# A change to a kernel

A Trainium2 kernel in raw Bass. Each change is traced through the code before it is run; then its result is given, and at the end why.

## The inputs

From the reference program:

~~~python
kernel_name = 'mk_gnn_preln_d1_gnn_r8_af5081'
_drawn_inputs = setup_inputs
def setup_inputs(seed: int=0):
    np.random.seed(seed)
    _w = jnp.asarray
    def _rec_inputs():
        import jax
        import jax.numpy as jnp
        _gk = jax.random.key(seed)
        x = -0.000202 + 1 * jax.random.normal(jax.random.fold_in(_gk, 1), (12500, 128), jnp.float32)
        src = jax.random.randint(jax.random.fold_in(_gk, 2), (200000,), 0, 12500, jnp.int32)
        dst = jax.random.randint(jax.random.fold_in(_gk, 3), (200000,), 0, 12500, jnp.int32)
        _o = jnp.argsort(dst, stable=True)
        src = src[_o]
        dst = dst[_o]
        return (x, src, dst)
    x, src, dst = _rec_inputs()
    def _L0_gnn_setup():
        import jax, jax.numpy as jnp
        import numpy as np
        N, E, F, H, L = (6250, 75000, 128, 128, 5)
        key = jax.random.key(seed)
        ks = jax.random.split(key, 16)
        s = 1.0 / np.sqrt(H)
        u = lambda k, shape: jax.random.uniform(k, shape, jnp.float32, -s, s)
        return {'x': jax.random.normal(ks[0], (N, F), jnp.float32), 'edge_index': jax.random.randint(ks[1], (2, E), 0, N, jnp.int64), 'enc_w1': u(ks[2], (H, F)), 'enc_b1': u(ks[3], (H,)), 'enc_w2': u(ks[4], (H, H)), 'enc_b2': u(ks[5], (H,)), 'conv_w': u(ks[6], (L, H, H)), 'gru_wih': u(ks[7], (3 * H, H)), 'gru_whh': u(ks[8], (3 * H, H)), 'gru_bih': u(ks[9], (3 * H,)), 'gru_bhh': u(ks[10], (3 * H,)), 'dec_w1': u(ks[11], (H, H)), 'dec_b1': u(ks[12], (H,)), 'dec_w2': u(ks[13], (F, H)), 'dec_b2': u(ks[14], (F,))}
    _L0_gnn_all = _L0_gnn_setup()
    _L0_gnn_in = {k: v for k, v in _L0_gnn_all.items() if k in ('enc_w1', 'enc_b1', 'enc_w2', 'enc_b2', 'conv_w', 'gru_wih', 'gru_whh', 'gru_bih', 'gru_bhh', 'dec_w1', 'dec_b1', 'dec_w2', 'dec_b2')}
    del _L0_gnn_all
    return {'x': x, 'src': src, 'dst': dst, 'L0_gnn_enc_w1': _L0_gnn_in['enc_w1'], 'L0_gnn_enc_b1': _L0_gnn_in['enc_b1'], 'L0_gnn_enc_w2': _L0_gnn_in['enc_w2'], 'L0_gnn_enc_b2': _L0_gnn_in['enc_b2'], 'L0_gnn_conv_w': _L0_gnn_in['conv_w'], 'L0_gnn_gru_wih': _L0_gnn_in['gru_wih'], 'L0_gnn_gru_whh': _L0_gnn_in['gru_whh'], 'L0_gnn_gru_bih': _L0_gnn_in['gru_bih'], 'L0_gnn_gru_bhh': _L0_gnn_in['gru_bhh'], 'L0_gnn_dec_w1': _L0_gnn_in['dec_w1'], 'L0_gnn_dec_b1': _L0_gnn_in['dec_b1'], 'L0_gnn_dec_w2': _L0_gnn_in['dec_w2'], 'L0_gnn_dec_b2': _L0_gnn_in['dec_b2']}
def setup_inputs(seed=0):
    import zlib
    import numpy as np
    out = dict(_drawn_inputs(seed))
    spreads = {}
    factors = {'L0_gnn_enc_w1': 3.444,
     'L0_gnn_enc_b1': 5.835,
     'L0_gnn_enc_w2': 3.867,
     'L0_gnn_enc_b2': 9.198,
     'L0_gnn_conv_w': 4.2,
     'L0_gnn_gru_wih': 2.715,
     'L0_gnn_gru_whh': 21.298,
     'L0_gnn_gru_bih': 200.0,
     'L0_gnn_gru_bhh': 200.0,
     'L0_gnn_dec_b1': 8.0,
     'L0_gnn_dec_b2': 4.985}
    for name, (base, spread) in spreads.items():
        noise = np.random.default_rng([zlib.crc32(name.encode()), seed]).standard_normal(out[name].shape)
        drawn = base * np.exp(spread * noise) if base else spread * noise
        out[name] = jnp.asarray(drawn.astype(out[name].dtype))
    for name, factor in factors.items():
        out[name] = (out[name] * factor).astype(out[name].dtype)
    return out
~~~

## The kernel

This version passes the check below. Parts that the changes do not touch are left out, as marked.

~~~python
from contextlib import ExitStack
import concourse.bass as bass
from concourse import mybir
P = 128
F32 = mybir.dt.float32
F32R = mybir.dt.float32r
BF16 = mybir.dt.bfloat16
FP16 = mybir.dt.float16
U8 = mybir.dt.uint8
U16 = mybir.dt.uint16
I16 = mybir.dt.int16
I32 = mybir.dt.int32
ALU = mybir.AluOpType
ACT = mybir.ActivationFunctionType
AX_X = mybir.AxisListType.X
N_NODES = 12500
N_EDGES = 200000
LAYERS = 5
H = 128
EPS = 1e-5
X_PARTS = 4
CHUNK = 512
J = CHUNK // P
CHUNKS = -(-N_NODES // CHUNK)
LAST = CHUNKS - 1
LAST_J = -(-(N_NODES - LAST * CHUNK) // P)
NODES_PAD = LAST * CHUNK + LAST_J * P
BLOCKS = NODES_PAD // P
TILES = -(-N_EDGES // P)
GT = 8
GROUPS = -(-TILES // GT)
GROUP_NODES = NODES_PAD // GROUPS
TILE_NODES = GROUP_NODES // GT
MARGIN = 64
ROWS = P
SHIFTS = 2 * MARGIN
PLACE = 2 * H
STEPS = CHUNK // GROUP_NODES
ITER_TILES = STEPS * GT
TAIL_GROUPS = GROUPS - LAST * STEPS
SLOTS = 4
TILE_COLS = CHUNKS * ITER_TILES
GROUP_COLS = CHUNKS * STEPS
SUM_COLS = CHUNK - MARGIN + SHIFTS + ROWS
DENSE_CHUNKS = 14
FIRST_DENSE = 11
PIECE = 7
PIECES = BLOCKS // PIECE
UNITS = ((0, 4), (4, 7))
STRIP_UNITS = PIECES * len(UNITS)
RING_UNITS = 2 * len(UNITS)
PORTIONS = PIECES // 2
PORTION = 2 * PIECE
AHEAD, FRONT, LIGHT = 6, 12, 7
FIRST_BUILT, FIRST_STRIP, FIRST_PORTION = 6, 9, 0
SUB = 4
SUBS = DENSE_CHUNKS * CHUNK // SUB
SET = 4
SET_NODES = SET * SUB
CHUNK_SETS = CHUNK // SET_NODES
SETS = DENSE_CHUNKS * CHUNK_SETS
EIGHTH = 64
EIGHTHS = CHUNK // EIGHTH
HALF = EIGHTH // 2
EIGHTH_SETS = EIGHTH // SET_NODES
ALL_EIGHTHS = DENSE_CHUNKS * EIGHTHS
ROW = PIECE * EIGHTH
SET_BANKS = SET // 2
SET_COLS = CHUNK // 2
G_LAST = 7
HOTS = 2
KEYS = BLOCKS * SUB // 2
KEY_SETS = CHUNK // SUB
GRAIN = 16
WIN_ROWS = N_EDGES // GRAIN + 8
FIRST_COLS = -(-TILE_COLS // P)
KEY_TILES = 3 * DENSE_CHUNKS
KEY_BANKS = -(-KEY_TILES // J)
def cuts(n, parts):
    return [(n * i + parts - 1) // parts for i in range(parts + 1)]
X_AT = cuts(LAST, X_PARTS)
assert GROUP_NODES * GROUPS == NODES_PAD and GROUPS % SLOTS == 0 and STEPS == 2 * SLOTS and TAIL_GROUPS == SLOTS
assert PLACE + ROWS + ROWS // 2 <= CHUNK and 2 * (SUM_COLS - CHUNK) <= CHUNK
assert MARGIN <= GROUP_NODES and TILE_NODES * GT == GROUP_NODES and FIRST_DENSE < DENSE_CHUNKS
assert PIECE * PIECES == BLOCKS and PIECES % 2 == 0 and KEYS <= SET_COLS and KEYS < 2048 and 2 * DENSE_CHUNKS % J == 0
assert LAST % (2 * X_PARTS) == 0 and ALL_EIGHTHS % 2 == 0 and SET == 4
W_FOLD, W_HH, W_ENC1, W_ENC2, W_DEC1, W_DEC2 = 0, 3, 7, 8, 10, 11
W_CONV = (9, 6, 12, 13, 14)
W_BLOCKS = 15
W_LATER = 7
B_ENC1, B_ENC2, B_IH, B_HH, B_DEC1 = 0, 1, 2, 5, 8
B_COLS = 9
R, Z, N = 0, 1, 2
DUMP_ROWS = P
G_STEPS = 11
N_LOADS = 4
N_EDGE_LOADS = 4
N_CONSTS = 13
N_FLAGS = 5
def tiles_of(c, s):
    return min(GT, TILES - (c * STEPS + s) * GT) if isinstance(c, int) else GT
def in_turn(a, b):
    n = len(a) + len(b)
    both = [(len(a) and (2 * i + 1) * n / len(a), True, x) for i, x in enumerate(a)]
    both += [(len(b) and (2 * i + 1) * n / len(b), False, x) for i, x in enumerate(b)]
    return [(first, x) for _, first, x in sorted(both)]
def in_stages(*stages, between=None):
    for number in range(CHUNKS + len(stages) - 1):
        for s in reversed(range(len(stages))):
            chunk = number - s
            if stages[s] and 0 <= chunk <= LAST:
                stages[s](chunk, LAST_J if chunk == LAST else J)
        if between:
            between(number)
def wait(engine, semaphore, value):
    if not isinstance(value, int) or value > 0:
        engine.wait_ge(semaphore, value)
class Stage:
    def __init__(self, layer):
        self.layer = layer
        self.first = layer == 0
        self.dense = FIRST_DENSE if self.first else DENSE_CHUNKS
        self.c0 = self.dense
        self.gathered_chunks = LAST - self.dense
        self.steps = GROUPS - self.dense * STEPS
        self.n_pieces = self.dense * PIECES
        self.end = self.steps - LIGHT
        first, end = (self.c0 - 1, STEPS - 1), (LAST, TAIL_GROUPS - 1)
        self.groups = [divmod(g, STEPS) for g in range(first[0] * STEPS + first[1], end[0] * STEPS + end[1] + 1)]
        self.halves = 2 * (end[0] + 1) - (2 * first[0] + first[1] // SLOTS)
        self.staged = end[0] + 1 - first[0]
        self.moves = LAST - self.c0
        self.old_loads = (CHUNKS, 0) if self.first else (self.dense + 1, self.gathered_chunks)
        earlier = [Stage(n) for n in range(layer)]
        self.v = layer * CHUNKS
        self.group = sum(len(e.groups) for e in earlier) - (first[0] * STEPS + first[1])
        self.half = sum(e.halves for e in earlier) - (2 * first[0] + first[1] // SLOTS)
        self.iteration = sum(e.staged for e in earlier) - first[0]
        self.moved = sum(e.moves for e in earlier)
        self.move0 = self.moved - self.c0
        self.carry0 = self.iteration + first[0] - layer - self.c0 + 1
        self.strips = sum(e.dense for e in earlier)
        self.old = [sum(e.old_loads[i] for e in earlier) for i in range(2)]
        self.tiles_before = [sum(tiles_of(c, s) for e in earlier for c, s in e.groups if s % SLOTS == slot) for slot in range(SLOTS)]
        self.spread_gru()
    def sets_to(self, step):
        if step < FIRST_BUILT:
            return -(-CHUNK_SETS * (step + 1) // FIRST_BUILT)
        return min(SETS, CHUNK_SETS - (CHUNK_SETS - SETS) * (step + 1 - FIRST_BUILT) // (self.end - FIRST_BUILT))
    def units_to(self, step):
        all_units = self.dense * STRIP_UNITS
        return max(0, min(all_units, -(-all_units * (step + 1 - FIRST_STRIP) // (self.end - FIRST_STRIP))))
    def widened_to(self, step):
        if step < FIRST_STRIP - 1:
            return 0
        return min(self.dense * STRIP_UNITS, self.units_to(step) + len(UNITS))
    def pieces_to(self, step):
        if step >= self.end:
            return self.n_pieces + (0 if self.layer == LAYERS - 1 else min(AHEAD, step + 1 - self.end))
        if self.first:
            return self.units_to(step) // len(UNITS)
        return FRONT - (FRONT - self.n_pieces) * (step + 1) // self.end
    def pieces_at(self, step):
        before = AHEAD if step < 0 else self.pieces_to(step - 1)
        return [divmod(m, PIECES) for m in range(before, self.pieces_to(step))]
    def strip_end(self, i):
        return next(t for t in range(-1, self.steps) if self.pieces_to(t) >= (i + 1) * PIECES)
    def spread_gru(self):
        ready = [(self.strip_end(i) + 2, i) for i in range(self.dense)]
        ready += [((d + 1) * STEPS + (2 if d < self.gathered_chunks - 1 else 1), self.dense + d) for d in range(self.gathered_chunks)]
        self.gru_at, at = {}, -3
        for step, chunk in sorted(ready) + [(self.steps, LAST)]:
            at = self.gru_at[chunk] = max(step, at + 3)
        self.order = sorted(self.gru_at, key=lambda chunk: self.gru_at[chunk])
        for i in range(self.dense - 1):
            assert self.gru_at[i] + 1 <= self.strip_end(i + 1)
        assert self.gru_at[LAST - 1] + 3 == self.gru_at[LAST] == self.steps
    def active(self, step):
        return [(chunk, step - self.gru_at[chunk] + 1) for chunk in self.order if 1 <= step - self.gru_at[chunk] + 1 <= G_LAST]
    def gathered(self, c, s):
        if not isinstance(c, int):
            at = self.c0 + 1
            return c * (2 * 16 * GT) + (self.gathered(at, s) - at * 2 * 16 * GT)
        slot = s % SLOTS
        return 16 * (self.tiles_before[slot] + sum(tiles_of(*g) for g in self.groups if g <= (c, s) and g[1] % SLOTS == slot))
    def bank_of(self, i):
        return i % 2 if 0 < self.layer < LAYERS - 1 else 0
    def bank_free(self, i):
        if i == 0:
            return self.strips - (self.layer > 1)
        return self.strips + i - (0 < self.layer < LAYERS - 1)
    def agg_bank(self, s):
        return 0 if self.first else s % 2
    def number_of(self, chunk):
        return self.order.index(chunk)
    def late_portions(self):
        return list(range((self.dense - 1) * J // PORTION, (self.dense * J - 1) // PORTION + 1))
    def piece(self, i, p):
        if not self.first and isinstance(i, int) and i == 0:
            late = Stage(self.layer - 1).late_portions() + [PORTIONS - 1]
            order = [portion for portion in range(PORTIONS) if portion not in late] + late
            return 2 * order[p // 2] + p % 2
        return p
    def unit(self, i, p, u):
        return (i + self.strips) * STRIP_UNITS + (p * len(UNITS) + u)
    def pieces_loaded(self, i, p):
        return (i + self.strips) * (16 * PIECES // 2) + 16 * (p // 2 + 1)
    def old_loaded(self, d, kind):
        return d * 16 + 16 * (self.old[kind] + 1)
def gnn(nc, x, src, dst, dst_next, firsts, group_firsts, dst_rows, windows, weights, biases, dec_b2, out):
    table = [nc.dram_tensor(f"table{i}", (NODES_PAD, 2 * H), F32, kind="Internal").ap() for i in range(2)]
    folded = nc.dram_tensor("folded", (LAYERS, P, 3 * H), F32, kind="Internal").ap()
    states = nc.dram_tensor("states", (CHUNKS, P, CHUNK), F32, kind="Internal").ap()
    adjacency = nc.dram_tensor("adjacency", (DENSE_CHUNKS, P, PIECES, EIGHTHS * ROW), U8, kind="Internal").ap()
    keys = nc.dram_tensor("keys", (P, 3 * SUBS), F32, kind="Internal").ap()
    sums = nc.dram_tensor("sums", (NODES_PAD + DUMP_ROWS, H), F32, kind="Internal").ap()
    def chunk_rows(rows, c, j):
        if j == J:
            return rows[0:LAST * CHUNK, :].rearrange("(c j p) f -> c p j f", p=P, j=J)[c, :, :, :]
        return rows[LAST * CHUNK:NODES_PAD, :].rearrange("(j p) f -> p j f", p=P)
    def by_tile(tile, j, f=H):
        return tile[:, 0:j * f].rearrange("p (j f) -> p j f", f=f)
    ctx = ExitStack()
    with ctx:
        def sb(name, shape, dt=F32):
            return ctx.enter_context(nc.sbuf_tensor(name, shape, dt))
        def ps(name):
            return ctx.enter_context(nc.psum_tensor(name, [P, CHUNK], F32))
        def sem(name):
            return ctx.enter_context(nc.semaphore(name))
        w = sb("w", [P, W_BLOCKS * H])
        b = sb("b", [P, B_COLS])
        b_rz = sb("b_rz", [P, 2])
        b2_all = sb("b2_all", [P, H])
        ones_all = sb("ones_all", [P, P])
        ones_bf = sb("ones_bf", [P, 1], BF16)
        identity = sb("identity", [P, P])
        src_all = sb("src_all", [P, TILE_COLS], I16)
        dst_rel = sb("dst_rel", [P, TILE_COLS], BF16)
        numbers = sb("numbers", [P, ROWS], BF16)
        starts = sb("starts", [P, GROUP_COLS], I32)
        flags = sb("flags", [P, N_FLAGS])
        n_outside = sb("n_outside", [1, 1], I32)
        src_stage = sb("src_stage", [P, ITER_TILES], I32)
        dst_stage = sb("dst_stage", [P, ITER_TILES])
        rows = sb("rows", [P, H])
        running = sb("running", [P, SUM_COLS])
        chunk_sum = sb("chunk_sum", [P, CHUNK])
        strip_sum = sb("strip_sum", [P, CHUNK])
        h_old = [sb("h_old0", [P, CHUNK]), sb("h_old1", [P, CHUNK])]
        gate_r = sb("gate_r", [P, CHUNK])
        gate_z = sb("gate_z", [P, CHUNK])
        gate_n = sb("gate_n", [P, CHUNK])
        diff = sb("diff", [P, CHUNK])
        h_new = sb("h_new", [P, CHUNK])
        pre_n = gate_r
        table_stage = sb("table_stage", [P, J * 2 * H])
        by_half = table_stage[:, :].bitcast(F32R).rearrange("p (j i f) -> p j i f", i=2, f=H)
        first_states = [h_new, chunk_sum]
        relu_h, decT = gate_n, diff
        out_stage = table_stage[:, 0:CHUNK]
        x_stage = table_stage[:, CHUNK:2 * CHUNK]
        x_norm, xT, encT = gate_r, gate_z, gate_n
        early_room = ExitStack()
        room = early_room.enter_context(nc.sbuf_tensor("room", [P, ROOM + HOT_ROOM], F32))
        early_room.close()
        parts = sb("parts", [P, BLOCKS, 2, H], F32R)
        counts = sb("counts", [P, 2, PIECE, CHUNK], F32R)
        raw = sb("raw", [P, 2, EIGHTHS, ROW], U8)
        messages = sb("messages", [P, SLOTS, GT, 2, H], F32R)
        selection = sb("selection", [P, 2, GT, ROWS], F32R)
        taken = [0]
        def carve(elements, dt=F32, size=4):
            at = taken[0]
            taken[0] += (elements * size + 3) // 4
            assert taken[0] <= ROOM
            piece = room[:, at:taken[0]]
            return piece if dt is F32 else piece.bitcast(dt)
        first_room = carve(NODES_PAD + DUMP_ROWS)
        x_rows = first_room[:, 0:NODES_PAD]
        zeros = first_room
        dst_f = carve(TILE_COLS)
        stats = carve(BLOCKS * 6).rearrange("p (k s) -> p k s", s=6)
        mean, rstd, ln_a, ln_b = (carve(BLOCKS) for _ in range(4))
        first_i = carve(FIRST_COLS, I32)
        first_f = carve(FIRST_COLS)
        limit_i = carve(DENSE_CHUNKS, I32)
        limit = carve(DENSE_CHUNKS)
        tile_f = carve(DENSE_CHUNKS)
        tile_i = carve(DENSE_CHUNKS, I32)
        start_f = carve(DENSE_CHUNKS)
        start_i = carve(DENSE_CHUNKS, I32)
        grain_i = carve(DENSE_CHUNKS, I32)
        b2_row = carve(H)[0:1, :]
        lower = carve(P)
        dump_i = carve(1, I32)
        dump = carve(1)
        tile_src = carve(1, I32)
        tile_dst = carve(1)
        tile_row = carve(1)
        tile_dup = carve(1)
        tile_index = carve(1, I32)
        tile_diag, tile_equal, tile_before, tile_messages, tile_sums = (carve(P) for _ in range(5))
        tile_halves = carve(2 * H)
        sum_rows = carve(CHUNK)
        cols_i = carve(ROWS, I32)
        group_firsts_i = carve(GROUP_COLS, I32)
        group_first = carve(GROUP_COLS)
        bases_i = carve(GROUP_COLS, I32)
        assert taken[0] <= BUILD_ROOM
        taken[0] = BUILD_ROOM
        edge_keys = carve(3 * SUBS)
        first_stages = [table_stage[:, :], carve(J * 2 * H)]
        assert taken[0] <= BLOCKS * 2 * H
        taken[0] = BLOCKS * 2 * H
        second = taken[0] + PIECE * CHUNK
        eighth_words = BLOCKS * EIGHTH // 4
        eighth_counts = room[:, second:second + 2 * eighth_words].bitcast(U16).rearrange("p (u k d) -> p u k d", u=2, d=HALF)
        eighth_rows = room[:, second:second + 2 * eighth_words].bitcast(U8).rearrange("p (u n e) -> p u n e", u=2, n=PIECES)
        keys_at = second + 2 * eighth_words
        chunk_keys = [room[:, keys_at:keys_at + 3 * KEY_SETS], h_old[1][:, 0:3 * KEY_SETS]]
        assert keys_at + 3 * KEY_SETS <= second + PIECE * CHUNK
        hot_words, low_words = SET * KEYS // 2, SET * P // 2
        w_later = w[:, W_LATER * H:W_BLOCKS * H]
        key_rooms = [room[:, ROOM:ROOM + hot_words], w_later[:, 0:hot_words]]
        low_rooms = [room[:, ROOM + hot_words:ROOM + HOT_ROOM], w_later[:, hot_words:hot_words + low_words]]
        key_hot = [r.bitcast(BF16).rearrange("p (t k) -> p t k", t=SET) for r in key_rooms]
        low_hot = [r.bitcast(BF16).rearrange("p (t k) -> p t k", t=SET) for r in low_rooms]
        key_cols = w_later[:, hot_words + low_words:hot_words + low_words + KEYS // 2].bitcast(FP16)
        assert hot_words + low_words + KEYS // 2 <= (W_BLOCKS - W_LATER) * H and 3 * KEY_SETS <= CHUNK
        t_low = carve(SUBS)
        start = t_low[:, 0:GROUP_COLS]
        dst_next_all_room = carve(max(TILE_COLS, SUBS), I32)
        dst_next_all = dst_next_all_room[:, 0:TILE_COLS]
        t_key = dst_next_all_room[:, 0:SUBS].bitcast(F32)
        limits_i = carve(SUBS, I32)
        t_in = limits_i.bitcast(F32)
        dst_i_room = carve(max(TILE_COLS, SUBS), I32)
        dst_i = dst_i_room[:, 0:TILE_COLS]
        src_i = carve(TILE_COLS, I32)
        limits = carve(SUBS)
        falls = limits[:, 0:TILE_COLS]
        before_limit = [carve(SUBS, BF16, 2) for _ in range(2)]
        tile_dsts = carve(SUBS, I32)
        edges = carve(2 * SUBS, I32)
        fold_stage = edges[:, 0:LAYERS * 3 * H].bitcast(F32).rearrange("p (l e) -> p l e", l=LAYERS)
        t_u = dst_i_room[:, 0:SUBS].bitcast(F32)
        t_high, t_weight = limits, t_in
        def by_sub(values):
            return values.rearrange("p (k e) -> p k e", e=P)
        first_halves = [stage.bitcast(F32R).rearrange("p (j i f) -> p j i f", i=2, f=H) for stage in first_stages]
        edges_of = edges.rearrange("p (k i e) -> p k i e", i=2, e=P)
        agg0_ps, strip_bank = ps("agg_ps"), ps("strip_ps")
        strip_ps = strip_bank[:, :]
        r_ps, z_ps = ps("r_ps"), ps("z_ps")
        four_ps = ctx.enter_context(nc.psum_tensor("four_ps", [P, 4 * CHUNK], F32))
        spare_ps, hn_ps, table_ps, dec_ps = (four_ps[:, i * CHUNK:(i + 1) * CHUNK] for i in range(4))
        agg_ps = [agg0_ps[:, :], spare_ps]
        placed_ps = [agg[:, PLACE:PLACE + ROWS] for agg in agg_ps]
        cols_ps = [agg[:, CHUNK - ROWS // 2:CHUNK] for agg in agg_ps]
        set_ps = [four_ps[:, i * SET_BANKS * CHUNK:(i + 1) * SET_BANKS * CHUNK].rearrange("p (t c) -> p t c", t=SET)[:, :, 0:KEYS] for i in range(2)]
        tr_ps, enc1_ps, enc2_ps = r_ps, z_ps, hn_ps
        key_ps = [dec_ps, strip_ps]
        fold_ps = [agg_ps[1], strip_ps]
        strip_banks = [strip_ps, dec_ps]
        edges_loaded = sem("edges_loaded")
        fold_sum = sem("fold_sum")
        fold_out = sem("fold_out")
        fold_stored = sem("fold_stored")
        fold_loaded = sem("fold_loaded")
        loaded = sem("loaded")
        x_loaded = [sem(f"x_loaded{i}") for i in range(X_PARTS)]
        consts = sem("consts")
        prep = sem("prep")
        hot_limits = sem("hot_limits")
        limit_sum = sem("limit_sum")
        tiles_found = sem("tiles_found")
        tile_dsts_loaded = sem("tile_dsts_loaded")
        windows_found = sem("windows_found")
        windows_loaded = sem("windows_loaded")
        b2_sum = sem("b2_sum")
        keys_made = sem("keys_made")
        keys_turned = sem("keys_turned")
        keys_out = sem("keys_out")
        keys_stored = sem("keys_stored")
        key_cols_there = sem("key_cols_there")
        keys_loaded = [sem("keys_loaded0"), sem("keys_loaded1")]
        weights_again = sem("weights_again")
        flags_sum = sem("flags_sum")
        n_ready = sem("n_ready")
        ln_var = sem("ln_var")
        ln_std = sem("ln_std")
        normed = sem("normed")
        transposed = sem("transposed")
        xT_ready = sem("xT_ready")
        enc1_done = sem("enc1_done")
        encT_ready = sem("encT_ready")
# ... lines 398 to 453 left out
        def wblock(k):
            return w[:, k * H:(k + 1) * H]
        def choose(engine, general, first_layer, layers):
            engine.wait_ge(n_ready, 1)
            with engine.If(engine.value_load(n_outside[0:1, 0:1], min_val=0, max_val=N_FLAGS * P) > 0):
                general()
            with engine.Else():
                first_layer(Stage(0))
                for layer in range(1, LAYERS):
                    layers(Stage(layer))
        @block.sync
        def _(sp):
# ... lines 466 to 471 left out
            def turn(count):
                if not isinstance(count, int):
                    sp.sem_inc(turns[3], 1)
            def store_state(c, j, ready, count):
                sp.wait_ge(ready, count)
                turn(count)
                sp.dma_start(states[c, :, 0:j * P], h_new[:, 0:j * P]).then_inc(state_stored, 16)
            def store_table(t, u, c, j):
                sp.wait_ge(table_out, u + 1)
                turn(u)
                sp.dma_start(chunk_rows(table[t], c, j), by_tile(table_stage, j, 2 * H)).then_inc(table_stored, 16)
            def load_x(n, c, j):
                wait(sp, out_ready, n)
                turn(n)
                sp.dma_start(by_tile(x_stage, j), chunk_rows(x, c, j)).then_inc(x_again, 16)
            def store_out(n, c, j):
                sp.wait_ge(out_ready, n + 1)
                turn(n)
                sp.dma_start(chunk_rows(out, c, j), by_tile(out_stage, j)).then_inc(out_stored, 16)
# ... lines 491 to 493 left out
            def load_fold(layer):
                if layer > 0:
                    sp.wait_ge(gates_ps, 4 * CHUNKS * layer)
                sp.dma_start(w[:, W_FOLD * H:(W_FOLD + 3) * H], folded[layer, :, :]).then_inc(fold_loaded, 16)
# ... lines 498 to 509 left out
            def load_old(c, j, buffer, last_use):
                if last_use is not None:
                    sp.wait_ge(gru, 5 * last_use + 3)
                    turn(last_use)
                sp.dma_start(h_old[buffer][:, 0:j * P], states[c, :, 0:j * P]).then_inc(h_loaded[buffer], 16)
            def new_state(layer, v, n, c, j):
                if layer < LAYERS - 1:
                    store_state(c, j, gru, 5 * v + 5)
                else:
                    load_x(n, c, j)
            def new_table(layer, v, n, c, j):
                if layer < LAYERS - 1:
                    store_table((layer + 1) % 2, v + CHUNKS, c, j)
                else:
                    store_out(n, c, j)
            def store_eighth(e):
                sp.wait_ge(counts_out, (e + 1) * EIGHTH_SETS)
                c, q = divmod(e, EIGHTHS)
                sp.dma_start(adjacency[c, :, :, q * ROW:(q + 1) * ROW], eighth_rows[:, e % 2, :, :]).then_inc(counts_stored[e % 2], 16)
            def load_keys(c):
                wait(sp, hot, (c - 1) * CHUNK_SETS)
                sp.dma_start(chunk_keys[c % 2].rearrange("p (i s) -> p i s", i=3),
                             keys.rearrange("p (i c s) -> c p i s", i=3, s=KEY_SETS)[c, :, :, :]).then_inc(keys_loaded[c % 2], 16)
            def load_piece(k, i, p):
                wait(sp, expanded, (i + k.strips) * STRIP_UNITS + (p - 2) * len(UNITS) + len(UNITS))
                if k.first and p == 0:
                    for u in range(2):
                        sp.wait_ge(counts_stored[u], 16 * (i + 1) * EIGHTHS // 2)
                sp.dma_start(raw[:, p % 2, :, :].rearrange("p q e -> p (q e)"), adjacency[i, :, k.piece(i, p), :]).then_inc(raw_loaded[p % 2], 16)
            def load_portion(layer, portion, stored):
                sp.wait_ge(table_stored, 16 * (CHUNKS * layer + stored + 1))
                a = portion * PORTION
                sp.dma_start(parts[:, a:a + PORTION, :, :].rearrange("p k i f -> p k (i f)").bitcast(F32),
                             table[layer % 2][a * P:(a + PORTION) * P, :].rearrange("(k p) f -> p k f", p=P)).then_inc(parts_loaded[portion], 16)
            def last_chunk_of(portion):
                return min(LAST, ((portion + 1) * PORTION - 1) // J)
            def next_portion(k, portion):
                if k.layer < LAYERS - 1:
                    sp.wait_ge(unit_used, (k.strips + k.dense - 1) * STRIP_UNITS + (portion + 1) * 2 * len(UNITS))
                    stored = max(k.number_of(c) for c in range(portion * PORTION // J, last_chunk_of(portion) + 1))
                    load_portion(k.layer + 1, portion, stored)
            def next_portions(k, step):
                late = k.late_portions()
                for portion in range(PORTIONS - 1):
                    used = (k.dense - 1) * PIECES + 2 * portion + 2
                    if portion not in late and k.pieces_to(step - 2) < used <= k.pieces_to(step - 1):
                        next_portion(k, portion)
                if step == k.gru_at[k.dense - 1] + 5:
                    for portion in late:
                        next_portion(k, portion)
            def first_layer(k):
                following = Stage(1)
                def load_after(i, p):
                    i, p = divmod(i * PIECES + p + 2, PIECES)
                    if i < k.dense:
                        load_piece(k, i, p)
                    else:
                        load_piece(following, i - k.dense, p)
                sp.wait_ge(state_stored, 16 * CHUNKS)
                sp.wait_ge(keys_out, KEY_BANKS)
# ... lines 570 to 575 left out
                def states_and_tables(step):
                    for chunk, t in k.active(step):
                        n, j = k.order.index(chunk), LAST_J if chunk == LAST else J
                        if t == 4:
                            if n + 1 < CHUNKS:
                                after = k.order[n + 1]
                                load_old(after, LAST_J if after == LAST else J, 0, n)
                            new_state(0, n, None, chunk, j)
                        if t == 5:
                            new_table(0, n, None, chunk, j)
                def after_unit(n):
                    n += len(UNITS)
                    if n < k.dense * STRIP_UNITS and n % len(UNITS) == len(UNITS) - 1:
                        load_after(*divmod(n // len(UNITS), PIECES))
                def after_set(m):
                    if (m + 1) % EIGHTH_SETS == 0:
                        store_eighth((m + 1) // EIGHTH_SETS - 1)
                    if (m + 1) % CHUNK_SETS == 0 and 2 <= (m + 1) // CHUNK_SETS + 1 < DENSE_CHUNKS:
                        load_keys((m + 1) // CHUNK_SETS + 1)
# ... lines 595 to 626 left out
                def load_after(i, p):
                    i, p = divmod(i * PIECES + p + 2, PIECES)
                    if i < DENSE_CHUNKS:
                        load_piece(k, i, p)
                    elif following:
                        load_piece(following, i - DENSE_CHUNKS, p)
# ... lines 633 to 660 left out
                def one_chunk(layer, c, j):
                    v = c + layer * CHUNKS
                    wait(sp, gru, 5 * (v - 1) + 3)
                    sp.sem_inc(turns[3], 1)
                    wait(sp, g_turned, v)
                    sp.dma_start(h_old[0][:, 0:j * P], states[c, :, 0:j * P]).then_inc(h_loaded[0], 16)
                    sp.dma_start(by_tile(sum_rows, j), chunk_rows(sums[0:NODES_PAD, :], c, j)).then_inc(g_rows, 16)
                    new_state(layer, v, c, c, j)
                    new_table(layer, v, c, c, j)
# ... lines 670 to 685 left out
            def const(instruction):
                n_consts[0] += 1
                instruction.then_inc(consts, 1)
# ... lines 689 to 726 left out
            def both_halves(k, c):
                gather_half(k, c, 0, range(SLOTS))
                gather_half(k, c, 1, range(SLOTS, STEPS))
            def layers(k):
                pool.wait_ge(table_stored, 16 * CHUNKS * (k.layer + 1))
                gather_half(k, k.c0 - 1, 1, [STEPS - 1])
                both_halves(k, k.c0)
                with pool.Fori(k.c0 + 1, LAST) as c:
                    both_halves(k, c)
                gather_half(k, LAST, 0, range(TAIL_GROUPS))
# ... lines 737 to 758 left out
        def _(act):
# ... lines 760 to 767 left out
            def take_transposes(c, j):
                n = j * P
                act.wait_ge(transposed, c + 1)
                wait(act, enc1_done, c)
                nc.scalar.activation(xT[:, 0:n], tr_ps[:, 0:n], ACT.Relu).then_inc(xT_ready, 1)
            def take_first(c, j):
                n = j * P
                act.wait_ge(enc1_done, c + 1)
                wait(act, enc2_done, c)
                nc.scalar.activation(encT[:, 0:n], enc1_ps[:, 0:n], ACT.Relu,
                                     bias=b[:, B_ENC1:B_ENC1 + 1]).then_inc(encT_ready, 1)
            def take_second(c, j):
                n = j * P
                act.wait_ge(enc2_done, c + 1)
                wait(act, table_sum, c - 1)
                wait(act, first_states_stored[c % 2], c // 2 * 16)
                nc.scalar.activation(first_states[c % 2][:, 0:n], enc2_ps[:, 0:n], ACT.Identity,
                                     bias=b[:, B_ENC2:B_ENC2 + 1]).then_inc(h0_ready, 1)
            def first_table(c, j):
                act.wait_ge(table_sum, c + 1)
                wait(act, first_tables_stored[c % 2], c // 2 * 16)
                nc.scalar.activation(first_halves[c % 2][:, 0:j, 0, :], by_tile(table_ps, j), ACT.Copy).then_inc(table_hi, 1)
# ... lines 790 to 801 left out
            def gates(v, j):
                n = j * P
                act.wait_ge(gates_ps, 4 * v + 1)
                wait(act, gru, 5 * v)
                nc.scalar.activation(gate_r[:, 0:n], r_ps[:, 0:n], ACT.Sigmoid, bias=b_rz[:, R:R + 1]).then_inc(gates_rz, 1)
                act.wait_ge(gates_ps, 4 * v + 2)
                nc.scalar.activation(gate_z[:, 0:n], z_ps[:, 0:n], ACT.Sigmoid, bias=b_rz[:, Z:Z + 1]).then_inc(gates_rz, 1)
            def candidate(v, j):
                n = j * P
                act.wait_ge(gru, 5 * v + 2)
                nc.scalar.activation(gate_n[:, 0:n], pre_n[:, 0:n], ACT.Tanh, bias=b[:, B_IH + N:B_IH + N + 1]).then_inc(cand, 1)
            def make_table(v, j, rows=table_ps):
                act.wait_ge(table_sum, v + (CHUNKS + 1))
                act.wait_ge(table_stored, 16 * (v + CHUNKS))
                nc.scalar.activation(by_half[:, 0:j, 0, :], by_tile(rows, j), ACT.Copy).then_inc(table_hi, 1)
            def relu_state(v, n, j):
                act.wait_ge(gru, 5 * v + 5)
                wait(act, dec1_done, n)
                nc.scalar.activation(relu_h[:, 0:j * P], h_new[:, 0:j * P], ACT.Relu).then_inc(relu_ready, 1)
            def relu_first(n, j):
                act.wait_ge(dec1_done, n + 1)
                wait(act, dec2_done, n)
                nc.scalar.activation(decT[:, 0:j * P], table_ps[:, 0:j * P], ACT.Relu, bias=b[:, B_DEC1:B_DEC1 + 1]).then_inc(decT_ready, 1)
            def sigmoid_out(n, j):
                act.wait_ge(dec_biased, n + 1)
                nc.scalar.activation(out_stage[:, 0:j * P], out_stage[:, 0:j * P], ACT.Sigmoid).then_inc(dec_sig, 1)
            def count_edges(m):
                eighth, j = divmod(m, EIGHTH_SETS)
                if j == 0:
                    wait(act, counts_stored[eighth % 2], 16 * (eighth // 2))
                act.wait_ge(built, m + 1)
                nc.scalar.activation(eighth_counts[:, eighth % 2, :, j * SET_NODES // 2:(j + 1) * SET_NODES // 2].rearrange("p k (t d) -> p k t d", t=SET),
                                     set_ps[m % 2].rearrange("p t (k d) -> p k t d", d=SUB // 2), ACT.Copy).then_inc(counts_out, 1)
# ... lines 835 to 852 left out
            def expand(k, i, p):
                for u in range(len(UNITS)):
                    expand_unit(k, i, p, u)
            def strip_done(k, i):
                act.wait_ge(unit_used, (i + k.strips + 1) * STRIP_UNITS)
                nc.scalar.activation(strip_sum[:, :], strip_banks[k.bank_of(i)], ACT.Copy).then_inc(strip_out, 1)
# ... lines 859 to 870 left out
            def first_layer(k):
                following = Stage(1)
                def gru_steps(step, *now):
                    for chunk, t in k.active(step):
                        n, j = k.order.index(chunk), LAST_J if chunk == LAST else J
                        if t in now and t == 2:
                            gates(n, j)
                        if t in now and t == 3:
                            candidate(n, j)
                        if t in now and t == 4:
                            make_table(n, j, r_ps)
                def unit_after(n):
                    i, m = divmod(n, STRIP_UNITS)
                    if m == 0 and i > 0:
                        strip_done(k, i - 1)
                    n += len(UNITS)
                    if n < k.dense * STRIP_UNITS:
                        i, m = divmod(n, STRIP_UNITS)
                        expand_unit(k, i, *divmod(m, len(UNITS)))
                for step in range(k.steps):
# ... lines 891 to 904 left out
                    if step >= k.end:
                        for i, p in k.pieces_at(step):
                            expand(following, i - k.dense, p)
                            if p == 0:
                                strip_done(k, k.dense - 1)
                for step in range(k.steps, k.steps + G_LAST):
                    gru_steps(step, 2, 3, 4)
# ... lines 912 to 914 left out
                def widen(i, p):
                    if i < DENSE_CHUNKS:
                        expand(k, i, p)
                    else:
                        expand(following, 0, p)
                    if p == 0 and i > 0:
                        strip_done(k, i - 1)
                def gru_steps(step):
                    active = k.active(step)
                    for chunk, t in active:
                        if t != 3:
                            chunk_step(layer, t, k.v + k.order.index(chunk), k.order.index(chunk), LAST_J if chunk == LAST else J)
                    for chunk, t in active:
                        if t == 3:
                            chunk_step(layer, t, k.v + k.order.index(chunk), k.order.index(chunk), LAST_J if chunk == LAST else J)
# ... lines 930 to 940 left out
                def one_chunk(layer, c, j):
                    v = c + layer * CHUNKS
                    gates(v, j)
                    candidate(v, j)
                    if layer < LAYERS - 1:
                        make_table(v, j)
                    else:
                        relu_state(v, c, j)
                        relu_first(c, j)
                        sigmoid_out(c, j)
# ... lines 951 to 959 left out
            def done(instruction):
                n_prep[0] += 1
                instruction.then_inc(prep, 1)
                dve.wait_ge(prep, n_prep[0])
            def on_each(row, n):
                return row.rearrange("p (t f) -> p t f", t=1).broadcast_to([P, n, row.shape[1]])
            def along(values, n):
                return values.rearrange("p (t f) -> p t f", f=1).broadcast_to([P, values.shape[1], n])
# ... lines 968 to 981 left out
            def stats_of(c, j):
                for t in range(j):
                    last = ops.bn_stats(stats[:, bass.ds(c * J + t, 1), :].rearrange("p a s -> p (a s)"),
                                        x_rows[:, bass.ds(c * CHUNK + t * H, H)])
                return last
# ... lines 987 to 1002 left out
            def normalize(c, j):
                wait(dve, transposed, c)
                for t in range(j):
                    at = c * J + t
                    one = bass.ds(at, 1)
                    last = ops.tensor_scalar(x_norm[:, t * H:(t + 1) * H], x_rows[:, bass.ds(at * H, H)],
                                             mean[:, one], rstd[:, one], ALU.subtract, ALU.mult)
                last.then_inc(normed, 1)
            def first_low_halves(c, j):
                dve.wait_ge(table_hi, c + 1)
                ops.tensor_tensor(first_halves[c % 2][:, 0:j, 1, :], by_tile(table_ps, j), first_halves[c % 2][:, 0:j, 0, :], ALU.subtract).then_inc(table_out, 1)
            def low_halves(u, j, rows=table_ps):
                dve.wait_ge(table_hi, u + 1)
                ops.tensor_tensor(by_half[:, 0:j, 1, :], by_tile(rows, j), by_half[:, 0:j, 0, :], ALU.subtract).then_inc(table_out, 1)
# ... lines 1017 to 1089 left out
            def stage(k, c):
                wait(dve, selected, c * STEPS + k.group)
                ops.tensor_copy(dst_stage[:, :], dst_rel[:, bass.ds(c * ITER_TILES, ITER_TILES)]).then_inc(dst_staged, 1)
                dve.wait_ge(dst_staged, c + (k.iteration + 1))
            def select(k, c, s):
                wait(dve, placed, c * STEPS + (k.group + s - 1))
                n = tiles_of(c, s)
                at = s * GT
                ops.tensor_tensor(selection[:, s % 2, 0:n, :], on_each(cols_ps[k.agg_bank(s)].bitcast(BF16), n),
                                  along(dst_stage[:, at:at + n], ROWS), ALU.is_equal).then_inc(selected, 1)
            def select_next(k, c, s, end):
                if s + 1 < STEPS:
                    if not (isinstance(c, int) and c == LAST and s + 1 >= end):
                        select(k, c, s + 1)
                else:
                    stage(k, c + 1)
                    select(k, c + 1, 0)
            def select_second(k, c, s):
                c, s = divmod(c * STEPS + s + 2, STEPS)
                if c * STEPS + s < GROUPS:
                    if s == 0:
                        stage(k, c)
                    select(k, c, s)
            def stage_src(c, half):
                n = SLOTS * GT
                at = half * n
                ops.tensor_copy(src_stage[:, at:at + n], src_all[:, bass.ds(c * ITER_TILES + at, n)]).then_inc(src_staged, 1)
            def combine(k, c, s):
                g = c * STEPS + (k.group + s)
                wait(dve, placed, g)
                dve.wait_ge(summed, g + 1)
                ops.tensor_reduce(rows[:, :], agg_ps[k.agg_bank(s)][:, 0:2 * H].rearrange("p (i f) -> p f i", i=2), AX_X, ALU.add).then_inc(combined, 1)
                if (s + 1) % SLOTS == 0 and not (isinstance(c, int) and c == LAST):
                    stage_src(c + 1, s // SLOTS)
            def clear(k, c):
                ops.memset(running[:, 0 if c < k.c0 else SUM_COLS - CHUNK:SUM_COLS], 0.0).then_inc(cleared, 1)
            def add(k, c, s):
                g = c * STEPS + (k.group + s)
                before = (s - 1) % STEPS * GROUP_NODES
                start_at = dve.value_load(starts[0:1, c * STEPS + s:c * STEPS + s + 1], min_val=0, max_val=SHIFTS)
                cols = running[:, bass.ds(start_at + before, ROWS)]
                dve.wait_ge(cleared, c + k.iteration + (0 if s == 0 else 1))
                wait(dve, agg_added, g)
                dve.wait_ge(placed, g + 1)
                ops.tensor_tensor(cols, cols, placed_ps[k.agg_bank(s)], ALU.add).then_inc(agg_added, 1)
            def move(k, c, sum_used):
                dve.wait_ge(agg_added, c * STEPS + k.group + 1)
                if c > k.c0:
                    if sum_used is not None:
                        dve.wait_ge(gates_ps, 4 * sum_used + 4)
                    ops.tensor_copy(chunk_sum[:, :], running[:, 0:CHUNK]).then_inc(chunk_moved, 1)
                    dve.wait_ge(chunk_moved, c + k.move0)
                ops.tensor_copy(running[:, 0:SUM_COLS - CHUNK], running[:, CHUNK:SUM_COLS]).then_inc(carried, 1)
                dve.wait_ge(carried, c + k.carry0)
                clear(k, c)
            def add_previous(k, c, s, sum_used):
                if s > 0:
                    add(k, c, s - 1)
                    if s == 1:
                        move(k, c, sum_used)
                else:
                    add(k, c - 1, STEPS - 1)
            def before_candidate(v, j, hn=hn_ps, i_n=r_ps):
                n = j * P
                dve.wait_ge(gates_rz, 2 * v + 1)
                dve.wait_ge(gates_ps, 4 * v + 3)
                wait(dve, cand, v)
                ops.scalar_tensor_tensor(out=pre_n[:, 0:n], in0=hn[:, 0:n], scalar=b[:, B_HH + N:B_HH + N + 1],
                                         in1=gate_r[:, 0:n], op0=ALU.add, op1=ALU.mult).then_inc(gru, 1)
                dve.wait_ge(gru, 5 * v + 1)
                dve.wait_ge(gates_ps, 4 * v + 4)
                ops.tensor_tensor(pre_n[:, 0:n], pre_n[:, 0:n], i_n[:, 0:n], ALU.add).then_inc(gru, 1)
# ... lines 1162 to 1179 left out
            def add_bias(n, j):
                dve.wait_ge(dec2_done, n + 1)
                dve.wait_ge(table_stored, 16 * CHUNKS * LAYERS)
                wait(dve, out_stored, 16 * n)
                ops.tensor_tensor(by_tile(out_stage, j), by_tile(dec_ps, j), on_each(b2_all[:, :], j), ALU.add).then_inc(dec_biased, 1)
            def add_x(n, j):
                dve.wait_ge(dec_sig, n + 1)
                dve.wait_ge(x_again, 16 * (n + 1))
                ops.tensor_tensor(out_stage[:, 0:j * P], out_stage[:, 0:j * P], x_stage[:, 0:j * P], ALU.add).then_inc(out_ready, 1)
# ... lines 1189 to 1204 left out
                def gru_steps(step):
                    for chunk, t in k.active(step):
                        n, j = k.order.index(chunk), LAST_J if chunk == LAST else J
                        if t == 2:
                            before_candidate(n, j, r_ps, z_ps)
                        if t == 3:
                            after_candidate(0, n, None, j, h_old[0])
                        if t == 4:
                            low_halves(n + CHUNKS, j, r_ps)
# ... lines 1214 to 1263 left out
                def gru_steps(step):
                    for chunk, t in k.active(step):
                        h = h_old[0 if chunk < DENSE_CHUNKS or chunk == LAST else 1]
                        chunk_step(layer, t, k.v + k.order.index(chunk), k.order.index(chunk), LAST_J if chunk == LAST else J, h)
# ... lines 1268 to 1343 left out
        def _(pe):
# ... lines 1345 to 1357 left out
            def rows_of(target, lhs, weight, j):
                for t in range(j):
                    last = mm(target[:, t * H:(t + 1) * H], lhs[:, t * P:(t + 1) * P], weight, start=True, stop=True)
                return last
            def turned_of(target, of, j):
                for t in range(j):
                    last = nc.tensor.transpose(target[:, t * H:(t + 1) * H], of[:, t * P:(t + 1) * P], identity[:, :])
                return last
            def transposes(c, j):
                pe.wait_ge(normed, c + 1)
                wait(pe, xT_ready, c)
                for t in range(j):
                    last = nc.tensor.transpose(tr_ps[:, t * P:(t + 1) * P], x_norm[:, t * H:(t + 1) * H], identity[:, :])
                last.then_inc(transposed, 1)
            def first_product(c, j):
                n = j * P
                pe.wait_ge(xT_ready, c + 1)
                wait(pe, encT_ready, c)
                mm(enc1_ps[:, 0:n], wblock(W_ENC1), xT[:, 0:n], start=True, stop=True).then_inc(enc1_done, 1)
            def second_product(c, j):
                n = j * P
                pe.wait_ge(encT_ready, c + 1)
                wait(pe, h0_ready, c)
                mm(enc2_ps[:, 0:n], wblock(W_ENC2), encT[:, 0:n], start=True, stop=True).then_inc(enc2_done, 1)
            def first_table(c, j):
                pe.wait_ge(h0_ready, c + 1)
                wait(pe, table_out, c)
                turned_of(table_ps, first_states[c % 2], j).then_inc(table_sum, 1)
# ... lines 1386 to 1412 left out
            def place_group(k, c, s):
                pe.wait_ge(combined, c * STEPS + (k.group + s + 1))
                nc.tensor.transpose(placed_ps[k.agg_bank(s)], rows[:, :], identity[:, :]).then_inc(placed, 1)
# ... lines 1416 to 1428 left out
            def gate_n_input(v, j, a):
                n = j * P
                pe.wait_ge(gates_rz, 2 * v + 1)
                mm(r_ps[:, 0:n], wblock(W_FOLD + N), a[:, 0:n], start=True, stop=True).then_inc(gates_ps, 1)
# ... lines 1433 to 1445 left out
            def early_candidate(v, j, a, h):
                n = j * P
                pe.wait_ge(gates_rz, 2 * v + 1)
                mm(r_ps[:, 0:n], wblock(W_HH + N), h[:, 0:n], start=True, stop=True).then_inc(gates_ps, 1)
                pe.wait_ge(gates_rz, 2 * v + 2)
                mm(z_ps[:, 0:n], wblock(W_FOLD + N), a[:, 0:n], start=True, stop=True).then_inc(gates_ps, 1)
            def make_table(layer, v, j, rows=table_ps):
                pe.wait_ge(gru, 5 * v + 5)
                pe.wait_ge(table_out, v + CHUNKS)
                turned_of(rows, h_new, j).then_inc(table_sum, 1)
            def decode_first(n, j):
                pe.wait_ge(relu_ready, n + 1)
                wait(pe, decT_ready, n)
                mm(table_ps[:, 0:j * P], wblock(W_DEC1), relu_h[:, 0:j * P], start=True, stop=True).then_inc(dec1_done, 1)
            def decode_second(n, j):
                pe.wait_ge(decT_ready, n + 1)
                wait(pe, dec_biased, n)
                rows_of(dec_ps, decT, wblock(W_DEC2), j).then_inc(dec2_done, 1)
            def build_counts(m):
                pe.wait_ge(hot, m + 1)
                wait(pe, counts_out, m - 1)
                for t in range(SET):
                    last = mm(set_ps[m % 2][:, t, :], low_hot[m % HOTS][:, t, :], key_hot[m % HOTS][:, t, :], start=True, stop=True, skip_group_check=True)
                last.then_inc(built, 1)
# ... lines 1470 to 1482 left out
            def sum_piece(k, i, p):
                for u in range(len(UNITS)):
                    sum_unit(k, i, p, u)
            def first_layer(k):
                c0 = k.c0
                following = Stage(1)
                def gru_steps(step, *now):
                    for chunk, t in k.active(step):
                        n, j = k.order.index(chunk), LAST_J if chunk == LAST else J
                        if chunk == LAST:
                            a, complete = running, (agg_added, k.group + GROUPS)
                        elif chunk < k.dense:
                            a, complete = strip_sum, (strip_out, chunk + 1)
                        else:
# ... lines 1497 to 1505 left out
                for step in range(k.steps):
# ... lines 1507 to 1521 left out
                    if step >= k.end:
                        for i, p in k.pieces_at(step):
                            sum_piece(following, i - k.dense, p)
                    gru_steps(step, 1)
                for step in range(k.steps, k.steps + G_LAST):
# ... lines 1527 to 1544 left out
                def sum_pieces(pieces):
                    for i, p in pieces:
                        if i < DENSE_CHUNKS:
                            sum_piece(k, i, p)
                        else:
                            sum_piece(following, 0, p)
                def last_chunk_step(t, v, n):
                    if t == 1:
                        gates(v, LAST_J, running, (agg_added, k.group + GROUPS), h_old[0], (h_loaded[0], k.old_loaded(DENSE_CHUNKS, 0)))
                    if t == 2:
                        gate_n_input(v, LAST_J, running)
                    if t == 4:
                        (decode_first(n, LAST_J) if last_layer else make_table(layer, v, LAST_J))
                    if t == 5 and last_layer:
                        decode_second(n, LAST_J)
                def gru_steps(step):
                    for chunk, t in k.active(step):
                        n = k.order.index(chunk)
                        if chunk == LAST:
                            last_chunk_step(t, k.v + n, n)
                        elif chunk < DENSE_CHUNKS:
                            chunk_step(k, t, 0, chunk, k.v + n, n)
                        else:
                            chunk_step(k, t, 1, chunk - DENSE_CHUNKS, k.v + n, n)
# ... lines 1569 to 1587 left out
                def one_tile(layer, t):
                    pe.wait_ge(g_step[layer], G_STEPS * t + 2)
                    mm(agg_ps[0][:, 0:P], ones_all[:, :], tile_diag, start=True, stop=True).then_inc(g_product[layer], 1)
                    pe.wait_ge(g_step[layer], G_STEPS * t + 4)
                    mm(agg_ps[1][:, 0:H], tile_equal, tile_messages, start=True, stop=True).then_inc(g_product[layer], 1)
# ... lines 1593 to 1615 left out
BUILD_ROOM = (PORTIONS - 2) * PORTION * 2 * H
HOT_ROOM = SET * KEYS // 2 + SET * P // 2
ROOM = (BLOCKS * 2 * H + 2 * PIECE * CHUNK + 2 * PIECE * CHUNK // 4 + SLOTS * GT * 2 * H + 2 * GT * ROWS)
def kernel(x, src, dst, L0_gnn_enc_w1, L0_gnn_enc_b1, L0_gnn_enc_w2, L0_gnn_enc_b2, L0_gnn_conv_w, L0_gnn_gru_wih,
# ... lines 1620 to 1623 left out
    def padded(index, filler, n):
        out = np.full(n, filler, np.int32)
        out[:len(index)] = np.asarray(index)
        return out
    def columns(flat):
        return np.ascontiguousarray(flat.reshape(-1, P).T)
    edges = TILE_COLS * P
    def rows_of_windows(flat):
        starts = flat[:(WIN_ROWS + P // GRAIN - 1) * GRAIN].reshape(-1, GRAIN)
        return np.concatenate([starts[i:i + WIN_ROWS] for i in range(P // GRAIN)], axis=1)
# ... lines 1634 to 1655 left out
    aps = [nc.dram_tensor(f"in_{k}", a.shape, mybir.dt.from_np(a.dtype), kind="ExternalInput").ap() for k, a in arrays.items()]
    out = nc.dram_tensor("out", (NODES_PAD, H), F32, kind="ExternalOutput").ap()
# ... lines 1658 to 1661 left out
~~~

## The check

Each version is built for the chip and then run in the instruction-level simulator with its race detector on. The run must end, and the outputs must be finite and agree with the reference within bounds. A version can fail by a data race, a semaphore race, a deadlock, NaN or inf, wrong values, a read of memory that it has not written, or a refusal by the build. The simulator fills memory that was never written with NaN and refuses most reads of bytes that still belong to an earlier tile.

## Change 1, to the kernel above

~~~diff
--- before.py
+++ after.py
@@ -43,7 +43,7 @@
 GROUP_COLS = CHUNKS * STEPS
 SUM_COLS = CHUNK - MARGIN + SHIFTS + ROWS
 DENSE_CHUNKS = 14
-FIRST_DENSE = 11
+FIRST_DENSE = 12
 PIECE = 7
 PIECES = BLOCKS // PIECE
 UNITS = ((0, 4), (4, 7))
~~~

### Trace

1. The diff has one hunk: `FIRST_DENSE = 11` becomes 12. Through `Stage(0)` it alters `dense`, `c0`, `steps`, `end`, `gru_at`, `order`, `late_portions`, and, for later layers, the offsets `strips`, `group`, `half`, `iteration`, `moved`. It touches semaphores `unit_used`, `table_stored`, `parts_loaded`, `counts_stored`. No tile shape changes.

2. Constants: CHUNKS=25, LAST=24, BLOCKS=98, PIECES=14, STRIP_UNITS=28, GROUPS=196, PORTIONS=7, PORTION=14 blocks. `FIRST_DENSE < DENSE_CHUNKS` holds, 12 < 14. Stage(0) now has dense=12, c0=12, steps=196-96=100, n_pieces=168, end=93.

3. Do the `spread_gru` asserts still hold? `units_to(s)` = ceil(336(s-8)/84) = 4(s-8), so `pieces_to(s)` = 2(s-8) and `strip_end(i)` = 15+7i. Dense chunks are ready at 17+7i, gathered ones at 10, 18, ..., 90, 97. Spacing by 3 gives gru_at for chunks 0 to 11: 17, 24, 31, 38, 45, 53, 61, 66, 73, 80, 87, 94. The tightest case is 61+1 <= 64. Chunk 22 is at 90, chunk 23 at 97, LAST at 100, and 97+3=100. All asserts pass, so the build goes on.

4. Can the faster strips outrun the adjacency build on the sync queue? `load_piece` for (i,0) comes from unit 28i-5, at step 7i+7. For i=1, step 14, `sets_to(13)` = 32+ceil(416*8/87) = 71, with 64 needed. For i=11, step 84, `sets_to(83)` = 32+373 = 405, with 384 needed. The eighths are issued before the wait on `counts_stored`, which closes this.

5. Ring parity: 12*28=336 units is a multiple of RING_UNITS=4, and `raw` goes by p % 2 with PIECES even. `bank_of` goes by i within the layer. `gathered` advances 2*16*8 a chunk from 13, as two full steps per slot require. These depend on no parity of dense. `expand_unit` and `sum_unit` are partly left out, so nothing is claimed of their waits.

6. Next are the portions loaded for layer 1. `late_portions()` is range((dense-1)*4//14, (dense*4-1)//14+1). With 11 it was 40//14=2 to 43//14=3, hence [2, 3]. With 12 it is 44//14=3 to 47//14=3, hence [3]. Portion 2 has become an early portion.

7. Which tables does portion 2 need? It holds blocks 28 to 41, hence chunks 28//4=7 to `last_chunk_of(2)` = 41//4 = 10. `stored` is the largest `number_of` over chunks 7, 8, 9, 10. The order by gru_at is 12, 0, 13, 1, 14, 2, 15, 3, 16, 4, 17, 5, 18, 6, 7, 19, 8, 20, 9, 21, 10. So chunk 10 is number 20. `sp.wait_ge(table_stored, 16 * (CHUNKS * layer + stored + 1))` with layer=1 demands 16*46 = 736.

8. When is that wait issued? In `next_portions`, used = 11*14+2*2+2 = 160. `pieces_to(87)` = 158 < 160 <= `pieces_to(88)` = 160, so step-1=88 and the wait stands at step 89.

9. When is chunk 10's table stored? The sync queue stores it itself: `if t == 5: new_table(0, n, None, chunk, j)`, and `store_table` carries the increment of `table_stored`. With gru_at[10]=87, t=5 is step 91. The last table stored by step 89 is chunk 21's, number 19, at step 83+4=87. That brings the count to 16*45 = 720.

10. Could another engine supply the last 16, or could the step variables differ? The printed increment for layer tables is only in `store_table` on sync. The call to `next_portions` is in left-out lines, but its own `step == k.gru_at[k.dense - 1] + 5`, one after the t=5 store, shows that it counts the same steps. Sync therefore stands at 720 waiting for 736, two steps before the DMA that would give it.

11. Does the passing version meet this anywhere? There portions 2 and 3 were both late, so chunk 10 was covered. In the new version portions 4 and 5 need chunks 14 to 20. Chunk 20's table is stored at step 80 and portion 5 is asked for at step 92, so those close. Portion 3 is late and asked for at step 99, after chunk 11's store at step 98. Portion 2 alone is misplaced.

12. Is the fast branch taken? The branch condition is computed in left-out lines. Sorted random destinations drift by roughly 14 nodes against a MARGIN of 64, so `n_outside` should be 0 and `first_layer` runs. Forecast: the build's assertions hold, then the sync engine stops for ever in layer 0 at portion 2's wait, and the others stall behind its missing stores and loads. This holds on every schedule.

Verdict before the run: it deadlocks (chance of passing: 4 in 100).

### Result

The version deadlocked.

~~~text
DeadlockException: Deadlock detected!
simulate(): machine quiescent with 10 timeline(s) still parked — deadlock:
  Core 0: SP waits for an instruction of its own.
  The program has branches, so an instruction said to be still to come may never run.
  Core 0: SP is stuck at I-1230 (DMACopy, kernel.py:542): table_stored (Sem171) is 720 and must be >= 736. SP I-1244 (DMACopy, kernel.py:482) would add 16, but comes 7 instructions after this wait, on the same engine; 79 more instructions would add to it.
  Core 0: PE is stuck at I-41880 (EventSemaphore, just before kernel.py:1440): h_loaded0 (Sem161) is 336 and must be >= 352. SP I-1232 (DMACopy, kernel.py:514) would add 16, but comes 1 instruction after I-1230, where SP is stuck; 63 more instructions would add to it.
  Core 0: DVE is stuck at I-22820 (TensorScalarPtr, kernel.py:1198): built (Sem173) is 439 and must be >= 440. PE I-41907 (Matmult, kernel.py:1468) would add 1, but comes 21 instructions after I-41880, where PE is stuck; 8 more instructions would add to it.
  Core 0: PL is stuck at I-4319 (EventSemaphore, just before kernel.py:724): summed (Sem154) is 92 and must be >= 93. PE I-41897 (Matmult, kernel.py:1410)
~~~

## Trying a fix

Steps 6 to 10 found it: SP's `table_stored`, 720 against 736, is portion 2's request before chunk 10's store. `late_portions` must also include portions holding the next-to-last dense chunk; it also sets `piece` order, so starting there keeps loads and uses agreed.

~~~diff
--- before.py
+++ after.py
@@ -195,5 +195,5 @@
         return self.order.index(chunk)
     def late_portions(self):
-        return list(range((self.dense - 1) * J // PORTION, (self.dense * J - 1) // PORTION + 1))
+        return list(range((self.dense - 2) * J // PORTION, (self.dense * J - 1) // PORTION + 1))
     def piece(self, i, p):
         if not self.first and isinstance(i, int) and i == 0:
~~~

With dense 12 the list becomes [2, 3]; with 14 it stays [3]. Portion 2 is requested at step 99, after chunk 10's store at step 91, and layer 1's first strip reads it after portions 0, 1, 4 and 5, as in the passing version. Its first six pieces need only 0, 1 and 4. The remaining risk is a left-out wait on adjacency chunks 12 and 13, or a fault beyond step 89, where SP stopped; both look small. Chance of passing: 84 in 100.

The patched version passed the check.

The pass confirms that making portion 2 late cures the wait, and that the adjacency waits the forecast worried about held in this run; it was not run on a chip. `FIRST_DENSE = 12` is kept. What goes is portion 2's early load, now asked for at step 99 although chunk 10's store comes at 91. The late list still goes by chunk numbers: no printed assertion compares a portion's request with `gru_at`.

## Why change 1 failed

The rule comes from code and message: an in-order stream cannot get past a wait that needs an increment carried by its own later instruction. The Trainium skill's architecture overview gives each engine its own instruction stream, synchronized through semaphores, so a chip would hang too (not run). Before the change, chunk 10 was the last dense chunk, and its first block, 40, lies in portion 2, so 40//14 = 2 put portion 2 on the late list; with 12 it is the next-to-last, which the list did not look at.

The trace in hindsight. The forecast was right. Steps 6 to 9 decided it. Step 10 inferred the order inside the step loop whose driver is left out; the message settles it. Step 4 also rested on an unprinted order of sets and units, and step 12 on `n_outside`, whose value is computed in left-out lines (the test itself is printed in `choose`); the stuck `built` wait fits the `first_layer` path. Step 5's unseen `expand_unit` and `sum_unit` waits were left open; the patched version, with the same 12, shows no fault there in the simulator.

To carry over. When a constant that sets a schedule changes, recompute every list derived from it, and for each wait on a queue whose own later instructions carry the increment, compare the step of the wait with the step of that increment. Check portions that straddle chunks other than the last.
